# Graph attention layer with segment softmax, projection, layer norms and MLP

A Trainium2 kernel in raw Bass, and a series of changes to it. Each change is traced through the code, then its result is given.

The kernel walks B blocks of nodes and edges, alternating between two sets of buffers chosen by `par`. SP loads node rows into `X[par]` and edge attributes into `aug_s[par]`, and Pool gathers the source and target rows of each edge into the upper slots of `X[par]` through `idx[par]`. The vector engine forms the norms, the running maximum and sums of the softmax and the residual sums, the tensor engine does transposes and matmuls, and the scalar engine does copies, exponentials, roots and Gelu. SP stores node rows to `out`, edge rows to `edge_rows` and running states to `states`; after the loop Pool scatters the finished edge rows into `out`, and a short last phase joins the segments that cross partitions. Counting semaphores such as `dense_in`, `gathered`, `x_edges_free`, `stored` and `state_stored` order all of this.

## The inputs

The reference program's inputs, by name, type and shape:

~~~text
x: float32 [100000, 64]
src: int32 [50000]
dst: int32 [50000]
edge_attr_32: float32 [50000, 32]
L0_gnn_Wq: float32 [64, 128]
L0_gnn_bq: float32 [128]
L0_gnn_Wk: float32 [64, 128]
L0_gnn_bk: float32 [128]
L0_gnn_Wv: float32 [64, 128]
L0_gnn_bv: float32 [128]
L0_gnn_We: float32 [32, 128]
L0_gnn_Wp: float32 [128, 64]
L0_gnn_bp: float32 [64]
L0_gnn_ln1_g: float32 [64]
L0_gnn_ln1_b: float32 [64]
L0_gnn_ln2_g: float32 [64]
L0_gnn_ln2_b: float32 [64]
L0_gnn_W1: float32 [64, 64]
L0_gnn_b1: float32 [64]
L0_gnn_W2: float32 [64, 64]
L0_gnn_b2: float32 [64]
~~~

## The kernel

This version passes the check below. Parts that the changes do not touch are left out, as marked.

~~~python
import concourse.bass as bass
from concourse import mybir
from contextlib import ExitStack
def gnn_layer(nc, x, src, dst, eattr, Wq, bq, Wk, bk, Wv, bv, We, Wp, bp,
              g1, be1, g2, be2, W1, b1, W2, b2, edge_rows, states, out):
    f32 = mybir.dt.float32
    i32 = mybir.dt.int32
    ALU = mybir.AluOpType
    ACT = mybir.ActivationFunctionType
    AX = mybir.AxisListType
    P = 128
    N, C = x.shape
    E, ED = eattr.shape
    H = 2
    HC = H * C
    NT, ET = 16, 8
    B = -(-E // (P * ET))
    EPP = B * ET
    PF = E // EPP
    EL = E - PF * EPP
    FULL_EA = EL // ET
    XT = NT + 2 * ET
    S0, D0 = NT, NT + ET
    OT = NT + ET
    NCH = OT // 8
    EPS = 1e-5
    FAR = float(2 ** 20)
    NEG = -1e30
    ROWS = P * NT
    LASTROWS = N - (B - 1) * ROWS
    LASTP = LASTROWS // NT
    SW = HC + 2 * H
    assert PF == P - 1 and EL % ET == 0 and LASTP * NT == LASTROWS and B % 2 == 1
    KS = C + ED + 1
    KD = C + 1
    ctx = ExitStack()
    with ctx:
        def sb(name, shape, dt=f32):
            return ctx.enter_context(nc.sbuf_tensor(name, shape, dt))
        def pb(name, shape):
            return ctx.enter_context(nc.psum_tensor(name, shape, f32))
        def sem(name):
            return ctx.enter_context(nc.semaphore(name))
# ... lines 44 to 80 left out
        X = [sb(f"X{i}", [P, XT, C]) for i in range(2)]
        Y = sb("Y", [P, XT, C])
        aug_s = [sb(f"aug_s{i}", [P, ET, KS]) for i in range(2)]
        aug_d = sb("aug_d", [P, ET, KD])
        O = [sb(f"O{i}", [P, OT, C]) for i in range(2)]
        XO = [sb(f"XO{i}", [P, OT, C]) for i in range(2)]
        OUTS = sb("OUTS", [P, NCH, 8 * C])
        rec = [sb(f"rec{i}", [P, ET, SW]) for i in range(2)]
        xst = sb("xst", [P, XT, 6])
        yst = sb("yst", [P, 2 * ET, 6])
# ... lines 91 to 95 left out
        VN = XT + 2 * ET + OT
        OV = XT + 2 * ET
# ... lines 98 to 103 left out
        qk = sb("qk", [P, ET, HC])
        alpha = sb("alpha", [P, H, ET + 1])
        mx = [sb(f"mx{i}", [P, H, ET + 1]) for i in range(2)]
        den = [sb(f"den{i}", [P, H, ET + 1]) for i in range(2)]
        ex = sb("ex", [P, 2, H, ET])
        cw = sb("cw", [P, 2, H, ET + 1])
        rden = sb("rden", [P, 2, H, ET])
        aggn = sb("aggn", [P, ET, HC])
        aggT = sb("aggT", [P, 2, 512])
        z2 = sb("z2", [P, NCH, 8 * C])
        z2T = sb("z2T", [P, NCH, 512])
        hid = sb("hid", [P, NCH, 512])
        ticks = sb("ticks", [P, 3])
        frec = sb("frec", [P, SW])
        xf = sb("xf", [P, C])
        fT = sb("fT", [P, 2, P])
        fsm = sb("fsm", [H, 6, P])
        fkeep = sb("fkeep", [H, 2, P])
        mj = sb("mj", [H, P + 1])
        dj = sb("dj", [H, P + 1])
        fk = sb("fk", [H, 8, P])
        fex = sb("fex", [H, 4, P])
        fcw = sb("fcw", [H, 4, P])
        bc = sb("bc", [P, 4, P])
        aj = sb("aj", [P, P + 1])
        fa = sb("fa", [P, 3, P])
        fflag = sb("fflag", [P, 2, H])
# ... lines 131 to 142 left out
        consts_in = sem("consts_in")
        built = sem("built")
        link_done = sem("link_done")
        w_placed = sem("w_placed")
# ... lines 147 to 197 left out
        proj_mm = sem("proj_mm")
        o_targets = sem("o_targets")
        o_stats = sem("o_stats")
        o_sums = sem("o_sums")
        o_diff2 = sem("o_diff2")
        o_v64 = sem("o_v64")
        o_var = sem("o_var")
        out_ready = sem("out_ready")
        stored = [sem(f"stored{i}") for i in range(NCH)]
        state_stored = [sem(f"state_stored{i}") for i in range(2)]
        rows_in = [sem(f"rows_in{i}") for i in range(2)]
        scattered = [sem(f"scattered{i}") for i in range(2)]
        ticked = sem("ticked")
        f_in = sem("f_in")
        f_link = sem("f_link")
        f_T = sem("f_T")
        f_exp_in = sem("f_exp_in")
        f_exp = sem("f_exp")
        f_coef = sem("f_coef")
        f_bc = sem("f_bc")
        f_agg = sem("f_agg")
        f_proj = sem("f_proj")
        f_var = sem("f_var")
        f_sd = sem("f_sd")
        f_z = sem("f_z")
# ... lines 223 to 229 left out
        def wide(ap, n):
            return ap.unsqueeze(2).broadcast_to([ap.shape[0], ap.shape[1], n])
        def rows(ap, n):
            return ap.unsqueeze(1).broadcast_to([ap.shape[0], n, ap.shape[1]])
        def tiles(ap):
            return ap.rearrange("p (t c) -> p t c", c=C)
        def flat(ap):
            return ap.rearrange("p a t -> p (a t)")
        ea_main = eattr[0:PF * EPP, :].rearrange("(p t) c -> p t c", t=EPP)
        ea_last = eattr[PF * EPP:E, :].rearrange("(p t) c -> p t c", p=1)
        PCUT = 96
        ECUT = 112
        block = ctx.enter_context(nc.Block())
        @block.sync
        def _(sp):
            def load_block(b, par, tail=False, full=True, first=False):
                if not first:
                    sp.wait_ge(x_nodes_free, b - 1)
                rows_ = LASTROWS if tail else ROWS
                xb = x[bass.ds(b * ROWS, rows_), :].rearrange("(p j) c -> p j c", j=NT)
                sp.dma_start(X[par][0:PCUT, 0:NT, :], xb[0:PCUT]).then_inc(dense_in[par], 16)
                sp.dma_start(X[par][PCUT:rows_ // NT, 0:NT, :], xb[PCUT:rows_ // NT])\
                  .then_inc(dense_in[par], 16)
                if not first:
                    sp.wait_ge(src_T, 2 * (b - 1))
                ea = aug_s[par][:, :, C:C + ED]
# ... lines 256 to 259 left out
                sp.dma_start(ea[PF:P], ea_last[:, bass.ds(b * ET, ET) if full else slice(0, ET), :])\
                  .then_inc(eattr_in[par], 16)
            def store_outputs(s, tail=False):
                b = s - 1
                rows_ = LASTROWS if tail else ROWS
                ob = out[bass.ds(b * ROWS, rows_), :].rearrange("(p j) c -> p j c", j=NT)
                for c in range(NCH - 1):
                    sp.wait_ge(out_ready, NCH * b + c + 1)
                    t = slice(8 * c, 8 * c + 8)
                    if tail:
                        sp.dma_start(ob[0:PCUT, t], tiles(OUTS[0:PCUT, c, :]))\
                          .then_inc(stored[c], 16)
                        sp.dma_start(ob[PCUT:LASTP, t], tiles(OUTS[PCUT:LASTP, c, :]))\
                          .then_inc(stored[c], 16)
                    else:
                        sp.dma_start(ob[:, t], tiles(OUTS[:, c, :])).then_inc(stored[c], 16)
                sp.wait_ge(out_ready, NCH * b + NCH)
                sp.dma_start(edge_rows[:, bass.ds(b * ET, ET), :], tiles(OUTS[:, NCH - 1, :]))\
                  .then_inc(stored[NCH - 1], 16)
            def store_states(s, par):
                sp.wait_ge(chain, ET * (s + 1))
                sp.dma_start(states[:, bass.ds(s * ET, ET), :], rec[par][:, :, :])\
                  .then_inc(state_stored[par], 16)
            sp.wait_ge(pads_set, 1)
# ... lines 284 to 318 left out
            sp.dma_start(b2row[:, :, :], b2.rearrange("(a t c) -> a t c", a=1, t=1)
                         .broadcast_to([1, 8, C])).then_inc(consts_in, 16)
            load_block(1, 1, first=True)
            store_states(0, 0)
            def step(s, par, **kw):
                load_block(s + 1, 1 - par, **kw)
                store_outputs(s)
                store_states(s, par)
            NF = (FULL_EA - 2) // 2
            with sp.Fori(0, NF) as k:
                step(2 * k + 1, 1)
                step(2 * k + 2, 0)
            s = 2 * NF + 1
            while s + 1 < FULL_EA or s % 2:
                step(s, s % 2, full=s + 1 < FULL_EA)
                s += 1
            with sp.Fori(s // 2, (B - 3) // 2) as k:
                step(2 * k, 0, full=False)
                step(2 * k + 1, 1, full=False)
            for s in range(B - 3, B):
                if s < B - 1:
                    step(s, s % 2, full=False, tail=s + 1 == B - 1)
                else:
                    store_outputs(s)
                    store_states(s, s % 2)
            store_outputs(B, tail=True)
            sp.wait_ge(stored[NCH - 1], 16 * B)
            sp.wait_ge(x_nodes_free, B)
            def load_rows(b, par):
                sp.dma_start(X[par][:, 0:ET, :], edge_rows[:, bass.ds(b * ET, ET), :])\
                  .then_inc(rows_in[par], 16)
                sp.dma_start(idx[par][:, 0:ET], scati[:, bass.ds(b * ET, ET)])\
                  .then_inc(rows_in[par], 16)
            load_rows(0, 0)
            load_rows(1, 1)
            with sp.Fori(1, B // 2) as k:
                for par in range(2):
                    sp.wait_ge(scattered[par], 16 * ET * k)
# ... lines 357 to 359 left out
            for c in range(NCH - 1):
                sp.wait_ge(stored[c], 16 * (B + 1))
        @block.gpsimd
        def _(pool):
            pool.memset(ident[:, :], 0.0).then_inc(built, 1)
            pool.memset(sel[:, :], 1.0).then_inc(built, 1)
            pool.wait_ge(built, 2)
            pool.affine_select(out=ident[:, :], in_=ident[:, :], compare_op=ALU.not_equal, fill=1.0,
                               base=0, pattern=[[-1, P]], channel_multiplier=1).then_inc(built, 1)
            pool.affine_select(out=sel[:, :], in_=sel[:, :], compare_op=ALU.is_ge, fill=0.0,
                               base=0, pattern=[[1, P]], channel_multiplier=-C).then_inc(built, 1)
            pool.wait_ge(built, 4)
            pool.affine_select(out=sel[:, :], in_=sel[:, :], compare_op=ALU.is_ge, fill=0.0,
                               base=C - 1, pattern=[[-1, P]], channel_multiplier=C).then_inc(built, 1)
            pool.iota(rowbase[:, :], [[0, 1]], base=-1, channel_multiplier=EPP,
                      allow_small_or_imprecise_dtypes=True).then_inc(built, 1)
            def tick(i, first=False):
                if not first:
                    pool.wait_ge(ticked, i)
                pool.tensor_tensor(ticks[:, 0:1], ticks[:, 1:2], ticks[:, 2:3], ALU.add)\
                    .then_inc(ticked, 1)
            pool.memset(ticks[:, :], 0.0).then_inc(built, 1)
            pool.wait_ge(built, 7)
            def gather_block(b, par, first=False):
                pool.wait_ge(idx_ready, b + 1)
                if not first:
                    pool.wait_ge(x_edges_free, b - 1)
                tick(b, first=first and b == 0)
                for t in range(2 * ET):
                    pool.indirect_dma_start(
                        X[par][:, S0 + t, :], None, x,
                        bass.IndirectOffsetOnAxis(ap=idx[par][:, t:t + 1], axis=0))\
                        .then_inc(gathered[par], 16)
            gather_block(0, 0, first=True)
            gather_block(1, 1, first=True)
            with pool.Fori(1, B // 2) as k:
                gather_block(2 * k, 0)
                gather_block(2 * k + 1, 1)
            gather_block(B - 1, 0)
            pool.wait_ge(state_stored[0], 16 * (B // 2 + 1))
            pool.wait_ge(state_stored[1], 16 * (B // 2))
            pool.wait_ge(w_ready, 1)
            pool.indirect_dma_start(frec[:, :], None, states.rearrange("p t c -> (p t) c"),
                                    bass.IndirectOffsetOnAxis(ap=fixi[:, 0:1], axis=0))\
                .then_inc(f_in, 16)
            pool.indirect_dma_start(xf[:, :], None, x,
                                    bass.IndirectOffsetOnAxis(ap=dstg[:, 0:1], axis=0))\
                .then_inc(f_in, 16)
            for c in range(NCH - 1):
                pool.wait_ge(stored[c], 16 * (B + 1))
            last_row = pool.to_reg(N - 1)
            def scatter_block(par, n):
                pool.wait_ge(rows_in[par], 32 * n)
                tick(B + 2 * (n - 1) + par)
                for t in range(ET):
                    pool.indirect_dma_start(
                        out, bass.IndirectOffsetOnAxis(ap=idx[par][:, t:t + 1], axis=0),
                        X[par][:, t, :], None, bounds_check=last_row, oob_is_err=False)\
                        .then_inc(scattered[par], 16)
            with pool.Fori(1, B // 2 + 1) as n:
                scatter_block(0, n)
                scatter_block(1, n)
            scatter_block(0, B // 2 + 1)
            pool.wait_ge(f_row, 1)
            pool.indirect_dma_start(out, bass.IndirectOffsetOnAxis(ap=fixi[:, 1:2], axis=0),
                                    frow[:, 5, :], None, bounds_check=N - 1, oob_is_err=False)\
                .then_inc(f_out, 16)
            pool.wait_ge(scattered[0], 16 * ET * (B // 2 + 1))
            pool.wait_ge(scattered[1], 16 * ET * (B // 2))
            pool.wait_ge(f_out, 16)
        @block.tensor
        def _(pe):
            pe.wait_ge(consts_in, 16 * 20)
            pe.wait_ge(w_placed, 1)
            def fold(outp, m, i, n, edge):
                lc, lb, lo = pick[m]
                def r(t):
                    return flat(t[:, i:i + n, :])
                pe.matmul(outp, lc[:, :], r(gwqkv), start=True, stop=False)
                pe.matmul(outp, lb[:, :], r(wqkv), start=False, stop=False)
                if edge:
                    for a in range(n):
                        pe.matmul(outp[:, a * HC:(a + 1) * HC], place_edge[:, :], we[:, :],
                                  start=False, stop=False)
                pe.matmul(outp, lo[:, :], r(bqkv), start=False, stop=True)
            fold(q_ps[0:KD, 0:HC], KD, 0, 1, False)
            fold(k_ps[0:KS, 0:2 * HC], KS, 1, 2, True)
            pe.matmul(tp[0][:, 0:C], center2[:, :], gw1[:, :], start=True, stop=True)
# ... lines 448 to 450 left out
            def transposes(bank, m, srcs, done):
                for j, a in enumerate(srcs):
                    ins = pe.transpose(tp[bank][0:m, j * P:(j + 1) * P], a, ident[:, :])
                ins.then_inc(done, 1)
            def stage_1(s, par, n, first):
                for h in range(2):
                    if h == 0:
                        pe.wait_ge(eattr_in[par], 48 * n)
                        pe.wait_ge(zsrc_ready, s + 1)
                        if not first:
                            pe.wait_ge(agg_ev, 2 * s)
                    else:
# ... lines 463 to 469 left out
                    pe.wait_ge(src_ev, 2 * s + h + 1)
                    if h or not first:
                        pe.wait_ge(qk_ready, 2 * s + h)
                        pe.wait_ge(q_evac, 2 * s + h)
# ... lines 474 to 480 left out
                    ins.then_inc(qk_mm, 1)
                    if not first:
                        pe.wait_ge(wv_ready, 2 * (s - 1) + h + 1)
                    for j in range(4):
# ... lines 485 to 488 left out
            def mlp(s, stage1):
                u = NCH * (s - 1)
                for c in range(NCH):
# ... lines 492 to 515 left out
                    ins.then_inc(mlp_mm, 1)
            def project(s, stage2):
                pe.wait_ge(aggn_ready, s + 1)
                for h, bank in enumerate((1, 0)):
# ... lines 520 to 540 left out
            last = rec[(B - 1) % 2]
            pe.wait_ge(f_in, 32)
            pe.transpose(k_ps[:, 0:P], frec[:, 0:HC], ident[:, :])
            pe.transpose(k_ps[:, P:2 * P], last[:, ET - 1, 0:HC], ident[:, :])
# ... lines 545 to 562 left out
            pe.matmul(q_ps[:, 0:C], ones_row[:, :], b2row[:, 0, :], start=True, stop=False)
            pe.matmul(q_ps[:, 0:C], fzT[:, 1, :], w2bd[0:C, 0:C], start=False, stop=True)\
              .then_inc(f_mlp, 1)
        @block.scalar
        def _(act):
            def stage_1(s):
                for h in range(2):
                    act.wait_ge(src_T, 2 * s + h + 1)
                    act.activation(srcT[:, h, :], tp[0][0:KS, :], ACT.Copy).then_inc(src_ev, 1)
                    act.wait_ge(dst_T, 2 * s + h + 1)
                    act.activation(dstT[:, h, :], tp[1][0:KD, :], ACT.Copy).then_inc(dst_ev, 1)
                    act.wait_ge(qk_mm, 2 * s + h + 1)
                    act.activation(q_sb[:, h, :], q_ps[:, :], ACT.Copy).then_inc(q_evac, 1)
                act.wait_ge(ex_ready, s + 1)
                act.activation(cw[:, :, :, 1:ET + 1].rearrange("p a h t -> p (a h) t"),
                               ex[:, :, :, :].rearrange("p a h t -> p (a h) t"), ACT.Exp)\
                   .then_inc(cw_ready, 1)
            def mlp(s):
                u = NCH * (s - 1)
                for c in range(NCH):
                    act.wait_ge(z_T, u + c + 1)
                    act.activation(z2T[:, c, :], tp[c % 2][:, :], ACT.Copy).then_inc(z_ev, 1)
                    act.wait_ge(hid_mm, u + c + 1)
                    act.activation(hid[:, c, :], hid_ps[:, :], ACT.Gelu, bias=b1g[:, 0:1])\
                       .then_inc(gelu_done, 1)
            def project(s):
                for h in range(2):
                    act.wait_ge(agg_T, 2 * s + h + 1)
                    act.activation(aggT[:, h, :], tp[1 - h][:, :], ACT.Copy).then_inc(agg_ev, 1)
            def relus(s):
                for i, (a, z) in enumerate(((S0, XT), (0, NT))):
                    act.wait_ge(centered, 2 * s + i + 1)
                    act.activation(Y[:, a:z, :], Y[:, a:z, :], ACT.Relu).then_inc(relued, 1)
            def roots(s, stage1, stage2):
                if stage1:
                    act.wait_ge(y_var, s + 1)
                if stage2:
                    act.wait_ge(o_var, s)
                act.activation(sd[:, :], vars_[:, :], ACT.Sqrt).then_inc(sd_ready, 1)
            relus(0)
            roots(0, True, False)
            stage_1(0)
            project(0)
            with act.Fori(0, B // 2) as k:
                for u in range(2):
                    s = 2 * k + 1 + u
# ... lines 609 to 612 left out
                    project(s)
            roots(B, False, True)
            mlp(B)
            act.wait_ge(f_exp_in, 1)
# ... lines 617 to 625 left out
               .then_inc(f_gelu, 1)
        @block.vector
        def _(dve):
            linked = [0]
            def link(ins):
                linked[0] += 1
                ins.then_inc(link_done, 1)
                dve.wait_ge(link_done, linked[0])
            dve.memset(dsti[:, :], N)
            dve.memset(dstg[:, :], 0)
            dve.memset(srci[:, :], 0).then_inc(pads_set, 1)
            for t in [w2bd[:, :], w1bd[:, :], place_edge[:, :], cw[:, :, :, :], den[1][:, :, :],
                      rec[1][:, :, :], dj[:, :], aj[:, :],
                      *(u[:, :] for m in (KS, KD) for u in pick[m])]:
                dve.memset(t, 0.0)
            dve.memset(vars_[:, :], 1.0)
            dve.memset(mx[1][:, :, :], NEG)
            dve.memset(mj[:, :], NEG)
            dve.memset(ones_row[:, :], 1.0)
            for i in range(2):
                dve.memset(aug_s[i][:, :, C + ED:KS], 1.0)
            dve.memset(keepm[:, :, :, 0:1], NEG)
            dve.memset(aug_d[:, :, C:KD], 1.0).then_inc(pads_set, 1)
            dve.wait_ge(pads_set, 2)
            dve.wait_ge(tables_in, 7 * 16)
            link(dve.tensor_copy(dstf[:, :], dsti[:, :]))
            link(dve.tensor_scalar(dstg[:, 0:EPP], dstf[:, 1:EPP + 1], float(N - 1), None, ALU.min))
            for b in range(2):
                dve.tensor_copy(idx[b][:, 0:ET], srci[:, b * ET:(b + 1) * ET])
# ... lines 655 to 662 left out
            dve.memset(keepm[:, 0, :, 1:2], NEG)
            link(dve.tensor_scalar(firstseg[:, :], dstf[:, 1:EPP + 1], dstf[:, 1:2], None,
                                   ALU.is_equal))
            link(dve.tensor_scalar(nofinal[:, :], firstseg[:, :], same[:, 0:1], None, ALU.mult))
            link(dve.tensor_tensor(nofinal[:, :], nofinal[:, :], same[:, 1:EPP + 1], ALU.max))
            link(dve.scalar_tensor_tensor(scati[:, :], nofinal[:, :], FAR, dstf[:, 1:EPP + 1],
                                          ALU.mult, ALU.add))
            link(dve.tensor_reduce(fix[:, 0:1], firstseg[:, :], AX.X, ALU.add))
            dve.wait_ge(built, 6)
            filled = firstseg[:, EPP - 1:EPP]
            dve.tensor_tensor(fixi[:, 0:1], fix[:, 0:1], rowbase[:, :], ALU.add)
# ... lines 674 to 682 left out
            dve.wait_ge(consts_in, 16 * 20)
            link(dve.tensor_scalar(center[:, :], ident[0:C, 0:C], -1.0 / C, None, ALU.add))
            for m in (KS, KD):
                dve.tensor_copy(pick[m][0][:, 0:C], center[:, :])
# ... lines 687 to 690 left out
            dve.tensor_copy(place_edge[:, C:C + ED], ident[0:ED, 0:ED])
            dve.tensor_scalar(gwqkv[:, :, :], wqkv[:, :, :], gcol[:, 0:1], None, ALU.mult)
            dve.tensor_scalar(gw1[:, :], w1[:, 0, :], gcol[:, 2:3], None, ALU.mult)\
               .then_inc(w_placed, 1)
            dve.wait_ge(w_folded, 1)
            dve.tensor_scalar(wq_s[:, :], q_ps[0:KD, 0:HC], float(C) ** -0.5, None, ALU.mult)
            dve.tensor_copy(flat(wkv_s[:, :, :]), k_ps[0:KS, 0:2 * HC])
            for h in range(2):
                a, z = h * C, (h + 1) * C
                dve.tensor_copy(w1bd[a:z, a:z], tp[0][a:z, 0:C])
            dve.tensor_tensor(b1g[:, :], b1col[:, :], hid_ps[:, 0:1], ALU.add).then_inc(w_ready, 1)
            def variances(st, w, sums, diff2, n, mean_to=None, mean_done=None):
                dve.tensor_tensor(w[:, 1, :], st[:, :, 1], st[:, :, 4], ALU.subtract)
                if mean_to is not None:
                    dve.tensor_tensor(w[:, 0, :], st[:, :, 1], st[:, :, 4], ALU.add)
                dve.tensor_tensor(w[:, 2, :], st[:, :, 2], st[:, :, 5], ALU.add).then_inc(sums, 1)
                dve.wait_ge(sums, n)
                if mean_to is not None:
                    dve.tensor_scalar(mean_to, w[:, 0, :], 0.5, None, ALU.mult)\
                       .then_inc(mean_done, 1)
                dve.tensor_tensor(w[:, 1, :], w[:, 1, :], w[:, 1, :], ALU.mult).then_inc(diff2, 1)
                dve.wait_ge(diff2, n)
                return dve.scalar_tensor_tensor(w[:, 3, :], w[:, 1, :], float(C // 4), w[:, 2, :],
                                                ALU.mult, ALU.add)
            def norms(s, par, n, refill):
                Xp = X[par]
                dve.wait_ge(dense_in[par], 32 * n)
                dve.wait_ge(gathered[par], 32 * ET * n)
                for t in range(XT):
                    ins = dve.bn_stats(xst[:, t, :], Xp[:, t, :])
                ins.then_inc(x_stats, 1)
                if refill:
                    dve.tensor_copy(idx[par][:, 0:ET], srci[:, bass.ds((s + 2) * ET, ET)])
                    dve.tensor_copy(idx[par][:, ET:2 * ET], dstg[:, bass.ds((s + 2) * ET, ET)])\
                       .then_inc(idx_ready, 1)
                dve.wait_ge(x_stats, s + 1)
                variances(xst, sm, x_sums, x_diff2, s + 1, mean[:, :], x_mean).then_inc(x_v64, 1)
                dve.wait_ge(x_mean, s + 1)
                for a, z in ((S0, XT), (0, NT)):
                    dve.tensor_tensor(Y[:, a:z, :], Xp[:, a:z, :], wide(mean[:, a:z], C),
                                      ALU.subtract).then_inc(centered, 1)
                dve.wait_ge(x_v64, s + 1)
                dve.tensor_scalar(vars_[:, 0:XT], sm[:, 3, :], 1.0 / C, EPS, ALU.mult, ALU.add)\
                   .then_inc(x_var, 1)
                dve.wait_ge(relued, 2 * s + 1)
                for t in range(2 * ET):
                    ins = dve.bn_stats(yst[:, t, :], Y[:, S0 + t, :])
                ins.then_inc(y_stats, 1)
                dve.wait_ge(x_var, s + 1)
                dve.tensor_scalar(sm2[:, 0, :], vars_[:, S0:XT], EPS, None, ALU.mult)
                dve.wait_ge(y_stats, s + 1)
                variances(yst, sm2, y_sums, y_diff2, s + 1).then_inc(y_v64, 1)
                dve.wait_ge(y_v64, s + 1)
                dve.scalar_tensor_tensor(vars_[:, XT:OV], sm2[:, 3, :], 1.0 / C, sm2[:, 0, :],
                                         ALU.mult, ALU.add).then_inc(y_var, 1)
            def inverse_roots(s):
                dve.wait_ge(sd_ready, s + 1)
                dve.reciprocal(rs[:, :], sd[:, :]).then_inc(rs_ready, 1)
                dve.wait_ge(rs_ready, s + 1)
            def z_second(s, par):
                for c in range(NCH):
                    dve.tensor_tensor(tiles(z2[:, c, :]), O[1 - par][:, 8 * c:8 * c + 8, :],
                                      wide(rs[:, OV + 8 * c:OV + 8 * c + 8], C), ALU.mult)\
                       .then_inc(z2_ready, 1)
            def final_chunk(s, c, par):
                dve.wait_ge(mlp_mm, NCH * (s - 1) + c + 1)
                dve.wait_ge(stored[c], 16 * (s - 1))
                dve.tensor_tensor(tiles(OUTS[:, c, :]), tiles(res_ps[:, :]),
                                  XO[1 - par][:, 8 * c:8 * c + 8, :], ALU.add)\
                   .then_inc(out_ready, 1)
            def attention(s, par, n, first, stage2):
                Xp, Op, XOp, R = X[par], O[par], XO[par], rec[par]
                dve.tensor_tensor(aug_s[par][:, :, 0:C], Y[:, S0:D0, :],
                                  wide(rs[:, XT:XT + ET], C), ALU.mult).then_inc(zsrc_ready, 1)
                dve.tensor_tensor(aug_d[:, :, 0:C], Y[:, D0:XT, :],
                                  wide(rs[:, XT + ET:OV], C), ALU.mult).then_inc(zdst_ready, 1)
                if stage2:
                    z_second(s, par)
                dve.wait_ge(relued, 2 * s + 2)
                dve.tensor_tensor(Op[:, 0:NT, :], Y[:, 0:NT, :], wide(rs[:, 0:NT], C), ALU.mult)
                dve.tensor_tensor(Op[:, NT:OT, :], Y[:, D0:XT, :], wide(rs[:, D0:XT], C),
                                  ALU.mult).then_inc(o_scaled, 1)
                for h in range(2):
# ... lines 774 to 799 left out
                                  keepm[:, bass.ds(s, 1), :, 1:ET + 1]
                                  .rearrange("p b h t -> p (b h) t"), ALU.add)\
                   .then_inc(ex_ready, 1)
                dve.wait_ge(o_nodes, s + 1)
                for t in range(NT):
                    dve.bn_stats(ost[:, t, :], Op[:, t, :])
                dve.tensor_tensor(XOp[:, 0:NT, :], Xp[:, 0:NT, :], Op[:, 0:NT, :], ALU.add)\
                   .then_inc(x_nodes_free, 1)
                dve.wait_ge(cw_ready, s + 1)
                dve.tensor_copy(cw[:, 1, :, 0:1], den[1 - par][:, :, ET:ET + 1])\
                   .then_inc(den_prev_in, 1)
                if stage2:
                    final_chunk(s, 0, par)
                if not first:
                    dve.wait_ge(state_stored[par], 16 * (n - 1))
                for h in range(2):
                    dve.wait_ge(v_mm, 2 * s + h + 1)
                    for g in range(H):
                        ins = dve.tensor_tensor(
                            R[:, 4 * h:4 * h + 4, g * C:(g + 1) * C],
                            v_ps[h][:, :].rearrange("p (t c) -> p t c", c=HC)
                            [:, :, g * C:(g + 1) * C],
                            wide(cw[:, 1, g, 1 + 4 * h:5 + 4 * h], C), ALU.mult)
                    ins.then_inc(wv_ready, 1)
                dve.wait_ge(den_prev_in, s + 1)
                dve.tensor_tensor_scan(flat(den[par][:, :, :]), flat(cw[:, 0, :, :]),
# ... lines 826 to 828 left out
                for t in range(ET):
                    prev = rec[1 - par][:, ET - 1, :] if t == 0 else R[:, t - 1, :]
                    if t > 0:
                        dve.wait_ge(chain, ET * s + t)
# ... lines 833 to 838 left out
                    if t == 0:
                        dve.wait_ge(den_ready, s + 1)
                        dve.tensor_scalar(rden[:, 0, :, :], den[par][:, :, 1:ET + 1], 1e-8,
                                          None, ALU.add).then_inc(den_eps, 1)
                        dve.tensor_copy(R[:, :, HC:HC + H].rearrange("p t h -> p h t"),
                                        m[:, :, 1:ET + 1])
                        dve.tensor_copy(R[:, :, HC + H:SW].rearrange("p t h -> p h t"),
                                        den[par][:, :, 1:ET + 1])
                    if t == 1:
                        dve.wait_ge(den_eps, s + 1)
                        dve.reciprocal(rden[:, 1, :, :], rden[:, 0, :, :]).then_inc(rden_ready, 1)
                    if stage2 and t in (3, 5):
                        final_chunk(s, (t - 1) // 2, par)
                dve.wait_ge(chain, ET * (s + 1))
                dve.wait_ge(rden_ready, s + 1)
                for g in range(H):
                    a, z = g * C, (g + 1) * C
                    ins = dve.tensor_tensor(aggn[:, :, a:z], R[:, :, a:z],
                                            wide(rden[:, 1, g, :], C), ALU.mult)
                ins.then_inc(aggn_ready, 1)
                dve.wait_ge(proj_mm, s + 1)
                dve.tensor_tensor(Op[:, NT:OT, :], tiles(res_ps[:, :]), Op[:, NT:OT, :],
                                  ALU.add).then_inc(o_targets, 1)
                dve.wait_ge(o_targets, s + 1)
                for t in range(NT, OT):
                    ins = dve.bn_stats(ost[:, t, :], Op[:, t, :])
                ins.then_inc(o_stats, 1)
                dve.tensor_tensor(XOp[:, NT:OT, :], Xp[:, D0:XT, :], Op[:, NT:OT, :], ALU.add)\
                   .then_inc(x_edges_free, 1)
                dve.wait_ge(o_stats, s + 1)
                variances(ost, sm3, o_sums, o_diff2, s + 1).then_inc(o_v64, 1)
                dve.wait_ge(o_v64, s + 1)
                dve.tensor_scalar(vars_[:, OV:VN], sm3[:, 3, :], 1.0 / C, EPS, ALU.mult, ALU.add)\
                   .then_inc(o_var, 1)
            def step(s, par, n, first=False, refill=True):
                norms(s, par, n, refill)
                inverse_roots(s)
                attention(s, par, n, first, not first)
            step(0, 0, 1, first=True)
            with dve.Fori(0, B // 2) as k:
                step(2 * k + 1, 1, k + 1)
                step(2 * k + 2, 0, k + 2)
            inverse_roots(B)
            z_second(B, B % 2)
            for c in range(NCH):
                final_chunk(B, c, B % 2)
            steps = [0]
            def flink(ins, to=None):
                if to is None:
                    steps[0] += 1
                    ins.then_inc(f_link, 1)
                    dve.wait_ge(f_link, steps[0])
                else:
                    ins.then_inc(to, 1)
# ... lines 893 to 907 left out
            flink(dve.tensor_tensor(fk[:, 4, :], fcw[:, 1, :], dL, ALU.mult))
            flink(dve.tensor_tensor_scan(dj[:, 1:P + 1], fcw[:, 0, :], fk[:, 4, :], 0.0,
                                         ALU.mult, ALU.add))
            dve.tensor_tensor(fk[:, 5, :], dF, fcw[:, 2, :], ALU.mult)
            flink(dve.tensor_tensor(fk[:, 6, :], dj[:, 0:P], fcw[:, 3, :], ALU.mult))
            flink(dve.tensor_tensor(fk[:, 5, :], fk[:, 5, :], fk[:, 6, :], ALU.add))
            flink(dve.tensor_scalar(fk[:, 6, :], fk[:, 5, :], 1e-8, None, ALU.add))
            flink(dve.reciprocal(fk[:, 7, :], fk[:, 6, :]))
            dve.tensor_copy(flat(fk[:, 0:2, :]), flat(fcw[:, 0:2, :]))
# ... lines 917 to 921 left out
            flink(dve.tensor_tensor(fa[:, 0, :], fT[:, 1, :], bc[:, 1, :], ALU.mult))
            flink(dve.tensor_tensor_scan(aj[:, 1:P + 1], bc[:, 0, :], fa[:, 0, :], 0.0,
                                         ALU.mult, ALU.add))
            flink(dve.tensor_tensor(fa[:, 0, :], aj[:, 0:P], bc[:, 3, :], ALU.mult))
            flink(dve.tensor_tensor(fa[:, 2, :], fa[:, 0, :], fa[:, 1, :], ALU.add), f_agg)
            def small_variance(row, c):
# ... lines 928 to 931 left out
                flink(dve.tensor_tensor(fsc[:, c:c + 1], fsc[:, c:c + 1], fsc[:, c:c + 1],
                                        ALU.mult))
                dve.tensor_scalar(fsc[:, c + 1:c + 2], fsc[:, c + 1:c + 2], 0.5, None, ALU.mult)
                flink(dve.scalar_tensor_tensor(fsc[:, c + 3:c + 4], fsc[:, c:c + 1],
                                               float(C // 4), fsc[:, c + 2:c + 3],
                                               ALU.mult, ALU.add))
                flink(dve.tensor_scalar(fsc[:, c + 4:c + 5], fsc[:, c + 3:c + 4], 1.0 / C, EPS,
                                        ALU.mult, ALU.add), f_var)
            dve.wait_ge(f_in, 32)
            small_variance(xf[:, :], 0)
            flink(dve.tensor_scalar(frow[:, 0, :], xf[:, :], fsc[:, 1:2], 0.0,
# ... lines 943 to 957 left out
_W = ["Wq", "bq", "Wk", "bk", "Wv", "bv", "We", "Wp", "bp", "ln1_g", "ln1_b", "ln2_g", "ln2_b",
      "W1", "b1", "W2", "b2"]
_INS = ["x", "src", "dst", "edge_attr_32"] + [f"L0_gnn_{n}" for n in _W]
def kernel(**inputs):
# ... lines 962 to 968 left out
    for name in _INS:
        a = _np.ascontiguousarray(inputs[name])
        arrays[f"in_{name}"] = a
        args.append(nc.dram_tensor(f"in_{name}", a.shape, _mybir.dt.from_np(a.dtype),
# ... lines 973 to 976 left out
    edge_rows = nc.dram_tensor("edge_rows", (128, per, c), f32, kind="Internal").ap()
    states = nc.dram_tensor("states", (128, per, 2 * c + 4), f32, kind="Internal").ap()
    out = nc.dram_tensor("out_0", (n, c), f32, kind="ExternalOutput").ap()
# ... lines 980 to 983 left out
~~~

## The check

Each version is built for the chip and then run in the instruction-level simulator with its race detector on. The run must end, and the outputs must be finite and agree with the reference within bounds. A version can fail by a data race (a PSUM bank conflict among them), a semaphore race, a deadlock, NaN or inf, wrong values, a read of memory that it has not written, or a refusal by the build. The simulator fills memory that was never written with NaN and refuses most reads of bytes that still belong to an earlier tile.

## Change 1, to the kernel above

~~~diff
--- before.py
+++ after.py
@@ -113,7 +113,6 @@
         z2 = sb("z2", [P, NCH, 8 * C])
         z2T = sb("z2T", [P, NCH, 512])
         hid = sb("hid", [P, NCH, 512])
-        ticks = sb("ticks", [P, 3])
         frec = sb("frec", [P, SW])
         xf = sb("xf", [P, C])
         fT = sb("fT", [P, 2, P])
@@ -207,7 +206,6 @@
         state_stored = [sem(f"state_stored{i}") for i in range(2)]
         rows_in = [sem(f"rows_in{i}") for i in range(2)]
         scattered = [sem(f"scattered{i}") for i in range(2)]
-        ticked = sem("ticked")
         f_in = sem("f_in")
         f_link = sem("f_link")
         f_T = sem("f_T")
@@ -373,18 +371,11 @@
                                base=C - 1, pattern=[[-1, P]], channel_multiplier=C).then_inc(built, 1)
             pool.iota(rowbase[:, :], [[0, 1]], base=-1, channel_multiplier=EPP,
                       allow_small_or_imprecise_dtypes=True).then_inc(built, 1)
-            def tick(i, first=False):
-                if not first:
-                    pool.wait_ge(ticked, i)
-                pool.tensor_tensor(ticks[:, 0:1], ticks[:, 1:2], ticks[:, 2:3], ALU.add)\
-                    .then_inc(ticked, 1)
-            pool.memset(ticks[:, :], 0.0).then_inc(built, 1)
-            pool.wait_ge(built, 7)
             def gather_block(b, par, first=False):
                 pool.wait_ge(idx_ready, b + 1)
                 if not first:
                     pool.wait_ge(x_edges_free, b - 1)
-                tick(b, first=first and b == 0)
+                pool.wait_ge(built, 6)
                 for t in range(2 * ET):
                     pool.indirect_dma_start(
                         X[par][:, S0 + t, :], None, x,
@@ -410,7 +401,7 @@
             last_row = pool.to_reg(N - 1)
             def scatter_block(par, n):
                 pool.wait_ge(rows_in[par], 32 * n)
-                tick(B + 2 * (n - 1) + par)
+                pool.wait_ge(f_in, 32)
                 for t in range(ET):
                     pool.indirect_dma_start(
                         out, bass.IndirectOffsetOnAxis(ap=idx[par][:, t:t + 1], axis=0),
~~~

The change deletes the `ticks` buffer, the `ticked` semaphore and the Pool `tick` instruction, and puts `pool.wait_ge(built, 6)` in `gather_block` and `pool.wait_ge(f_in, 32)` in `scatter_block` instead. Two things are to be checked: whether each indirect DMA is still ordered after the writes of `idx` and `X` that it depends on, and whether the counts awaited on `built` and `f_in` match their remaining increments.

The deleted `tick` read and wrote only `ticks`, and `ticked` was raised by Pool alone, so neither carried news from the vector engine or SP. `gather_block` keeps `pool.wait_ge(idx_ready, b + 1)`, raised behind the vector copies into `idx`, and `pool.wait_ge(x_edges_free, b - 1)`, raised by the read of `Xp[:, D0:XT, :]` in step b - 2. `scatter_block` keeps `pool.wait_ge(rows_in[par], 32 * n)`: `load_rows` issues two DMAs of 16, one into `X[par]` and one into `idx[par]`. The Trainium skill's page "DMA: Bandwidth & Descriptors" puts a wait on the issuing sequencer before dispatch, so these waits hold back every indirect DMA behind them.

On `built`, two memsets, three `affine_select` calls and the `iota` add 1 each. That makes 6 without the `ticks` memset, and 6 is awaited. On `f_in`, the gathers into `frec` and `xf` add 16 each, and Pool issues both ahead of the first `scatter_block`, so 32 needs nothing later. Both conditions stay true on every further pass.

Verdict: it passes the check.

Result: the version passed the check.

## Change 2, to the kernel above

This one passes the check and is taken as given; a later change starts from it.

~~~diff
--- before.py
+++ after.py
@@ -752,13 +752,14 @@
                     dve.tensor_tensor(tiles(z2[:, c, :]), O[1 - par][:, 8 * c:8 * c + 8, :],
                                       wide(rs[:, OV + 8 * c:OV + 8 * c + 8], C), ALU.mult)\
                        .then_inc(z2_ready, 1)
-            def final_chunk(s, c, par):
+            def final_chunk(s, c, par, early=False):
                 dve.wait_ge(mlp_mm, NCH * (s - 1) + c + 1)
-                dve.wait_ge(stored[c], 16 * (s - 1))
+                if not early:
+                    dve.wait_ge(stored[c], 16 * (s - 1))
                 dve.tensor_tensor(tiles(OUTS[:, c, :]), tiles(res_ps[:, :]),
                                   XO[1 - par][:, 8 * c:8 * c + 8, :], ALU.add)\
                    .then_inc(out_ready, 1)
-            def attention(s, par, n, first, stage2):
+            def attention(s, par, n, early, stage2):
                 Xp, Op, XOp, R = X[par], O[par], XO[par], rec[par]
                 dve.tensor_tensor(aug_s[par][:, :, 0:C], Y[:, S0:D0, :],
                                   wide(rs[:, XT:XT + ET], C), ALU.mult).then_inc(zsrc_ready, 1)
@@ -809,8 +810,8 @@
                 dve.tensor_copy(cw[:, 1, :, 0:1], den[1 - par][:, :, ET:ET + 1])\
                    .then_inc(den_prev_in, 1)
                 if stage2:
-                    final_chunk(s, 0, par)
-                if not first:
+                    final_chunk(s, 0, par, early)
+                if not early:
                     dve.wait_ge(state_stored[par], 16 * (n - 1))
                 for h in range(2):
                     dve.wait_ge(v_mm, 2 * s + h + 1)
@@ -848,7 +849,7 @@
                         dve.wait_ge(den_eps, s + 1)
                         dve.reciprocal(rden[:, 1, :, :], rden[:, 0, :, :]).then_inc(rden_ready, 1)
                     if stage2 and t in (3, 5):
-                        final_chunk(s, (t - 1) // 2, par)
+                        final_chunk(s, (t - 1) // 2, par, early)
                 dve.wait_ge(chain, ET * (s + 1))
                 dve.wait_ge(rden_ready, s + 1)
                 for g in range(H):
~~~

## Change 3, to the kernel above

~~~diff
--- before.py
+++ after.py
@@ -870,12 +870,14 @@
                 dve.wait_ge(o_v64, s + 1)
                 dve.tensor_scalar(vars_[:, OV:VN], sm3[:, 3, :], 1.0 / C, EPS, ALU.mult, ALU.add)\
                    .then_inc(o_var, 1)
-            def step(s, par, n, first=False, refill=True):
+            def step(s, par, n, early=False, stage2=True, refill=True):
                 norms(s, par, n, refill)
                 inverse_roots(s)
-                attention(s, par, n, first, not first)
-            step(0, 0, 1, first=True)
-            with dve.Fori(0, B // 2) as k:
+                attention(s, par, n, early, stage2)
+            step(0, 0, 1, early=True, stage2=False)
+            step(1, 1, 1, early=True)
+            step(2, 0, 2)
+            with dve.Fori(1, B // 2) as k:
                 step(2 * k + 1, 1, k + 1)
                 step(2 * k + 2, 0, k + 2)
             inverse_roots(B)
~~~

The change takes steps 1 and 2 of the vector engine out of its `Fori`, which now starts at 1, and gives `step` separate `early` and `stage2` arguments. Two things are to be checked: whether `step(1, 1, 1, early=True)` skips only a `state_stored` wait that nothing depends on, and whether the peeled steps and the loop give every step its `s`, `par` and `n` exactly once.

`early=True` reaches the `first` parameter of `attention`, where it skips `dve.wait_ge(state_stored[par], 16 * (n - 1))`. For `step(1, 1, 1, early=True)` the target would be 16 * 0 = 0, which holds from the start. The buffer that this step fills is `rec[1]`. `store_states(0, 0)` reads `rec[0]`, and `store_states(1, 1)` reads `rec[1]` only after `chain` reaches ET * 2 = 16, which step 1 itself raises. No earlier store is unprotected, and `final_chunk` keeps its own wait on `stored[c]`.

Under the old bounds, k = 0 gave `step(1, 1, 1)` and `step(2, 0, 2)`, the two peeled calls. `stage2` is False for step 0 and True afterwards, equal to the former `not first`. The loop now begins with k = 1, giving `step(3, 1, 2)` and `step(4, 0, 3)`, and ends with k = B // 2 - 1, giving s = B - 2 and B - 1 because B is odd. Steps 0 to B - 1 each occur once, and `n` counts the blocks of its `par` without a gap, as `dense_in[par]` at `32 * n` requires.

Verdict: it passes the check.

Result: the version passed the check.

## Change 4, on top of change 2

~~~diff
--- before.py
+++ after.py
@@ -635,7 +635,7 @@
             dve.memset(dstg[:, :], 0)
             dve.memset(srci[:, :], 0).then_inc(pads_set, 1)
             for t in [w2bd[:, :], w1bd[:, :], place_edge[:, :], cw[:, :, :, :], den[1][:, :, :],
-                      rec[1][:, :, :], dj[:, :], aj[:, :],
+                      rec[1][:, :, :], X[0][:, :, :], X[1][:, :, :], dj[:, :], aj[:, :],
                       *(u[:, :] for m in (KS, KD) for u in pick[m])]:
                 dve.memset(t, 0.0)
             dve.memset(vars_[:, :], 1.0)
@@ -871,12 +871,14 @@
                 dve.wait_ge(o_v64, s + 1)
                 dve.tensor_scalar(vars_[:, OV:VN], sm3[:, 3, :], 1.0 / C, EPS, ALU.mult, ALU.add)\
                    .then_inc(o_var, 1)
-            def step(s, par, n, first=False, refill=True):
+            def step(s, par, n, early=False, stage2=True, refill=True):
                 norms(s, par, n, refill)
                 inverse_roots(s)
-                attention(s, par, n, first, not first)
-            step(0, 0, 1, first=True)
-            with dve.Fori(0, B // 2) as k:
+                attention(s, par, n, early, stage2)
+            step(0, 0, 1, early=True, stage2=False)
+            step(1, 1, 1, early=True)
+            step(2, 0, 2)
+            with dve.Fori(1, B // 2) as k:
                 step(2 * k + 1, 1, k + 1)
                 step(2 * k + 2, 0, k + 2)
             inverse_roots(B)
~~~

The change zeroes `X[0]` and `X[1]` during vector setup and takes steps 1 and 2 out of the vector `Fori`, with `early=True` for step 1. Two things are to be checked: whether the first DMA writes into `X` are ordered after these memsets, and whether the `stored` and `state_stored` waits that step 1 skips protect no earlier store from `OUTS` or `rec[1]`.

The vector engine raises `pads_set` on the `srci` memset and again on the `aug_d` memset. `X[0][:, :, :]` and `X[1][:, :, :]` are zeroed between the two. SP waits `sp.wait_ge(pads_set, 1)`, which the `srci` memset alone satisfies. `store_states(0, 0)` waits for `chain` from step 0, and step 0 needs `dense_in[0]` at 32, so block 0 is issued into `X[0]` before `load_block(1, 1, first=True)`. For b = 0 `load_block` has no count to await: `first` skips `x_nodes_free`, and without it the target is -1. The DMA into `X[0][0:PCUT, 0:NT, :]` is thus ordered behind `srci` and not behind the memset of the same bytes, which may zero loaded rows. The load of `X[1]`, one load later, is issued behind `sp.wait_ge(pads_set, 2)`, which covers the memset of `X[1]`.

In step 1 the skipped targets are `16 * (s - 1)` = 0 on `stored[c]` and `16 * (n - 1)` = 0 on `state_stored[1]`. The first stores from `OUTS` and `rec[1]` await `out_ready` and `chain` from that step, so those skips lose nothing. The load of `X[0]` remains unordered.

Verdict: it fails with a data race.

Result: the version failed with a data race.

~~~text
RaceCondition: Single-core race (core 0)
WRITE(X0) without proper synchronization with prior op WRITE(X0) which is DVE instruction #10, but this WRITE is only synchronized with DVE instructions through #3. The current op is SDMA packets on HWDGE queue of SP (qSPDynamicHW) engines 0,1,2,3,4,5,6,7,8,9,10,11,12,13,14,15 (#7 on engine 0).
Prior Instruction I-1497 : DVE Memset out=[dt.float32@X0_set:[[2048, 128], [1, 2048]]] mode=Const constant=0 
Current Instruction I-60 :  SP DMACopy out=[dt.float32@X0_set:[[2048, 96], [1, 1024]]] in=[dt.float32@in_x_set:[[1024, 96], [1, 1024]]] queue=qSPDynamicHW mode=Copy oob_is_err=True cce_op=AluOpType.bypass single_packet=False ant_dge_precooked=True  update:S[dense_in0]+=16
~~~

## Change 5, on top of change 1

~~~diff
--- before.py
+++ after.py
@@ -626,7 +626,7 @@
             dve.memset(dstg[:, :], 0)
             dve.memset(srci[:, :], 0).then_inc(pads_set, 1)
             for t in [w2bd[:, :], w1bd[:, :], place_edge[:, :], cw[:, :, :, :], den[1][:, :, :],
-                      rec[1][:, :, :], dj[:, :], aj[:, :],
+                      rec[1][:, :, :], X[0][:, :, :], X[1][:, :, :], dj[:, :], aj[:, :],
                       *(u[:, :] for m in (KS, KD) for u in pick[m])]:
                 dve.memset(t, 0.0)
             dve.memset(vars_[:, :], 1.0)
~~~

The change adds `X[0]` and `X[1]` to the list of buffers that the vector engine fills with zero before its second increment of `pads_set`. Two things are to be checked: whether the first `dense_in` loads into `X` are issued only after these memsets have finished, and whether the wait on `idx_ready` in `gather_block` orders the first gathers into `X` after them.

`pads_set` is raised twice by the vector engine, on the `srci` memset and on the `aug_d` memset. The list with `X[0][:, :, :]` and `X[1][:, :, :]` runs between the two. SP waits `sp.wait_ge(pads_set, 1)`, which covers `dsti`, `dstg` and `srci` only. `store_states(0, 0)`, right after `load_block(1, 1, first=True)`, needs `chain` from step 0, and step 0 needs `dense_in[0]` at 32; block 0 is therefore issued into `X[0]` before either. For b = 0 `load_block` has no `x_nodes_free` count to await, since `first` skips it and the target would be -1. The Trainium skill's page "Trainium Architecture — The Big Picture" says that engines run in parallel and synchronize only through semaphores. The load can land in `X[0]` first and the memset then put zeros over it. `load_block(1, 1, first=True)` is issued later, behind `sp.wait_ge(pads_set, 2)`, which orders it behind the memset of `X[1]`.

`idx` is filled after `dve.wait_ge(pads_set, 2)`, so `idx_ready` puts the first gathers behind both memsets. That order covers the slots from `S0` up, while the node slots `0:NT` of `X[0]` have two unordered writers.

Verdict: it fails with a data race.

Result: the version failed with a data race.

~~~text
RaceCondition: Single-core race (core 0)
WRITE(X0) without proper synchronization with prior op WRITE(X0) which is DVE instruction #10, but this WRITE is only synchronized with DVE instructions through #3. The current op is SDMA packets on HWDGE queue of SP (qSPDynamicHW) engines 0,1,2,3,4,5,6,7,8,9,10,11,12,13,14,15 (#7 on engine 0).
Prior Instruction I-1480 : DVE Memset out=[dt.float32@X0_set:[[2048, 128], [1, 2048]]] mode=Const constant=0 
Current Instruction I-60 :  SP DMACopy out=[dt.float32@X0_set:[[2048, 96], [1, 1024]]] in=[dt.float32@in_x_set:[[1024, 96], [1, 1024]]] queue=qSPDynamicHW mode=Copy oob_is_err=True cce_op=AluOpType.bypass single_packet=False ant_dge_precooked=True  update:S[dense_in0]+=16
~~~
